# A change to a kernel

A Trainium2 kernel in Tile for eight cores. Each change is traced through the code before it is run; then its result is given, and at the end why.

## The inputs

From the reference program:

~~~python
kernel_name = 'mk_adaln_d1_jaxref_r4_f38356'
_drawn_inputs = setup_float32
def setup_float32(seed: int=0):
    np.random.seed(seed)
    _w = jnp.asarray
    def _L0_attn_setup():
        import jax, jax.numpy as jnp
        import numpy as np
        HEADS = 16
        DIM_HEAD = 64
        SCALE = DIM_HEAD ** (-0.5)
        key = jax.random.key(0)
        k1, k2, k3 = jax.random.split(key, 3)
        B, N, D = (4, 1024, 256)
        inner = HEADS * DIM_HEAD
        x = jax.random.normal(k1, (B, N, D), dtype=jnp.float32)
        w_qkv = jax.random.normal(k2, (D, 3 * inner), dtype=jnp.float32) * D ** (-0.5)
        w_out = jax.random.normal(k3, (inner, D), dtype=jnp.float32) * inner ** (-0.5)
        b_out = jnp.zeros((D,), dtype=jnp.float32)
        return {'x': x, 'w_qkv': w_qkv, 'w_out': w_out, 'b_out': b_out}
    _L0_attn_in = _L0_attn_setup()
    def _L0_ffn_setup():
        import jax, jax.numpy as jnp
        import numpy as np
        B, S, F, E, K = (4, 256, 256, 8, 2)
        H = 4 * F
        key = jax.random.key(0)
        ks = jax.random.split(key, 7)
        def xavier(k, shape):
            fan_in, fan_out = (shape[-2], shape[-1])
            scale = jnp.sqrt(6.0 / (fan_in + fan_out))
            return jax.random.uniform(k, shape, jnp.float32, -scale, scale)
        return {'x': jax.random.normal(ks[0], (B, S, F), jnp.float32), 'Wg': xavier(ks[1], (F, E)), 'bg': jnp.zeros((E,), jnp.float32), 'W1': xavier(ks[2], (E, F, H)), 'b1': jnp.zeros((E, H), jnp.float32), 'W2': xavier(ks[3], (E, H, F)), 'b2': jnp.zeros((E, F), jnp.float32)}
    _L0_ffn_in = _L0_ffn_setup()
    _L0_c = _w((lambda *s: np.random.randn(*s).astype(np.float32) * 0.05)(1, 256))
    _L0_wmod = _w((lambda *s: np.random.randn(*s).astype(np.float32) * 0.05)(256, 6 * 256) * 256 ** (-0.5))
    _d = {'L0_attn_x': _L0_attn_in['x'], 'L0_attn_w_qkv': _L0_attn_in['w_qkv'], 'L0_attn_w_out': _L0_attn_in['w_out'], 'L0_attn_b_out': _L0_attn_in['b_out'], 'L0_ffn_Wg': _L0_ffn_in['Wg'], 'L0_ffn_bg': _L0_ffn_in['bg'], 'L0_ffn_W1': _L0_ffn_in['W1'], 'L0_ffn_b1': _L0_ffn_in['b1'], 'L0_ffn_W2': _L0_ffn_in['W2'], 'L0_ffn_b2': _L0_ffn_in['b2'], 'L0_c': _L0_c, 'L0_wmod': _L0_wmod}
    _x0 = _d['L0_attn_x']
    _d['L0_attn_x'] = jax.random.normal(jax.random.fold_in(jax.random.key(0), 1), (1, 4096, 256), dtype=_x0.dtype)
    del _x0
    return _d
def setup_float32(seed=0):
    import zlib
    import numpy as np
    out = dict(_drawn_inputs(seed))
    spreads = {'L0_attn_b_out': (0.0, 0.32),
     'L0_ffn_bg': (0.0, 0.504),
     'L0_ffn_b1': (0.0, 0.512),
     'L0_ffn_b2': (0.0, 0.417)}
    factors = {}
    for name, (base, spread) in spreads.items():
        noise = np.random.default_rng([zlib.crc32(name.encode()), seed]).standard_normal(out[name].shape)
        drawn = base * np.exp(spread * noise) if base else spread * noise
        out[name] = jnp.asarray(drawn.astype(out[name].dtype))
    for name, factor in factors.items():
        out[name] = (out[name] * factor).astype(out[name].dtype)
    return out
def setup_inputs():
    return {k: jnp.asarray(v).astype(jnp.bfloat16) for k, v in setup_float32(0).items()}
~~~

## The kernel

This version passes the check below.

~~~python
import concourse.bass as bass
import concourse.mybir as mybir
BF = mybir.dt.bfloat16
F32 = mybir.dt.float32
ALU = mybir.AluOpType
ACT = mybir.ActivationFunctionType
AX = mybir.AxisListType
def input_shard_spec():
    return {"L0_attn_x": (None, ("core_a", "core_b", "hbm"), None)}
def kernel(tc, ins, outs):
    nc = tc.nc
    V, S, T, G, SY = nc.vector, nc.scalar, nc.tensor, nc.gpsimd, nc.sync
    x, wqkv, wout, bout = (ins["L0_attn_x"], ins["L0_attn_w_qkv"], ins["L0_attn_w_out"], ins["L0_attn_b_out"])
    Wg, bg, W1, b1, W2, b2 = (ins["L0_ffn_" + k] for k in ("Wg", "bg", "W1", "b1", "W2", "b2"))
    cvec, wmod = ins["L0_c"], ins["L0_wmod"]
    out = outs[0]
    NC = 8
    from contextlib import ExitStack
    es = ExitStack()
    with es:
        P1 = es.enter_context(tc.sbuf_pool(name="const", bufs=1))
        W = es.enter_context(tc.sbuf_pool(name="work", bufs=2))
        def sb(shape, dt, name):
            return P1.tile(shape, dt, name=name)
        x_sb = sb([128, 4, 256], BF, "x_sb")
        SY.dma_start(out=x_sb[:], in_=x[0].rearrange("(c p) d -> p c d", p=128))
        c_sb = sb([2, 128], BF, "c_sb")
        SY.dma_start(out=c_sb[:], in_=cvec[0].rearrange("(k p) -> k p", p=128))
        wm = sb([128, 2, 1536], BF, "wm")
        SY.dma_start(out=wm[:, :, 0:512], in_=wmod[:, 0:512].rearrange("(k p) c -> p k c", p=128))
        wqk = sb([128, 2, 2048], BF, "wqk")
        wq_r = wqkv[:, :].rearrange("(k p) c -> p k c", p=128)
        SY.dma_start(out=wqk[:, :, 0:1024], in_=wq_r[:, :, 0:1024])
        SY.dma_start(out=wqk[:, :, 1024:2048], in_=wq_r[:, :, 1024:2048])
        wv = sb([128, 2, 1024], BF, "wv")
        SY.dma_start(out=wv[:], in_=wq_r[:, :, 2048:3072])
        SY.dma_start(out=wm[:, :, 512:1536], in_=wmod[:, 512:1536].rearrange("(k p) c -> p k c", p=128))
        wo = sb([128, 8, 256], BF, "wo")
        SY.dma_start(out=wo[:], in_=wout[:, :].rearrange("(j p) c -> p j c", p=128))
        bo = sb([1, 256], BF, "bo")
        SY.dma_start(out=bo[:], in_=bout[:].rearrange("(o d) -> o d", o=1))
        wg = sb([128, 2, 8], BF, "wg")
        SY.dma_start(out=wg[:], in_=Wg[:, :].rearrange("(k p) e -> p k e", p=128))
        bgt = sb([1, 8], BF, "bgt")
        SY.dma_start(out=bgt[:], in_=bg[:].rearrange("(o d) -> o d", o=1))
        b1r = sb([64, 128], BF, "b1r")
        SY.dma_start(out=b1r[:], in_=b1[:, :].rearrange("e (c p) -> (e c) p", p=128))
        b2t = sb([8, 256], BF, "b2t")
        SY.dma_start(out=b2t[:], in_=b2[:, :])
        w1, w2 = [], []
        for e in range(8):
            a = sb([128, 2, 1024], BF, f"w1_{e}")
            SY.dma_start(out=a[:], in_=W1[e].rearrange("(k p) h -> p k h", p=128))
            b = sb([128, 8, 256], BF, f"w2_{e}")
            SY.dma_start(out=b[:], in_=W2[e].rearrange("(k p) f -> p k f", p=128))
            w1.append(a)
            w2.append(b)
        ident = sb([128, 128], BF, "ident")
        G.memset(ident[:], 0.0)
        G.affine_select(out=ident[:], in_=ident[:], compare_op=ALU.not_equal, fill=1.0, base=0,
                        pattern=[[-1, 128]], channel_multiplier=1)
        ones_r = sb([1, 128], BF, "ones_r")
        V.memset(ones_r[:], 1.0)
        mhalf = sb([128, 4], F32, "mhalf")
        G.memset(mhalf[:], -0.5)
        def rstd_of(mv, n, name):
            ve = sb([128, n], F32, name + "_ve")
            V.tensor_scalar(out=ve[:], in0=mv, scalar1=1e-5, scalar2=None, op0=ALU.add)
            r = sb([128, n], F32, name + "_r")
            G.tensor_tensor(out=r[:], in0=ve[:], in1=mhalf[:, 0:n], op=ALU.pow)
            return r
        with tc.psum_pool(name="psA", bufs=2) as PA, tc.psum_pool(name="psC", bufs=1) as PC:
            st = sb([128, 4, 6], F32, "st1")
            mv = sb([128, 4, 2], F32, "mv1")
            for c in range(4):
                V.bn_stats(out=st[:, c, :], in_=x_sb[:, c, :])
            for c in range(4):
                V.bn_aggr(out=mv[:, c, :], in_=st[:, c, :])
            r1 = rstd_of(mv[:, :, 1], 4, "ln1")
            xh = sb([128, 4, 256], BF, "xh")
            for c in range(4):
                V.tensor_scalar(out=xh[:, c, :], in0=x_sb[:, c, :], scalar1=mv[:, c, 0:1], scalar2=r1[:, c:c + 1],
                                op0=ALU.subtract, op1=ALU.mult)
            ps = PA.tile([128, 128], BF, name="pt", tag="t", padded_shape=None) if False else PA.tile([128, 1024], BF, name="pt", tag="t")
            T.transpose(ps[:, 0:2], c_sb[:], ident[0:2, 0:2])
            cT = sb([128, 2], F32, "cT")
            V.tensor_copy(out=cT[:], in_=ps[:, 0:2])
            sg = sb([128, 2], F32, "sg")
            S.activation(out=sg[:], in_=cT[:], func=ACT.Exp, scale=-1.0)
            V.tensor_scalar(out=sg[:], in0=sg[:], scalar1=1.0, scalar2=None, op0=ALU.add)
            V.reciprocal(out=sg[:], in_=sg[:])
            sc = sb([128, 2], BF, "sc")
            V.tensor_tensor(out=sc[:], in0=cT[:], in1=sg[:], op=ALU.mult)
            pm = PA.tile([128, 512], F32, name="pm", tag="t")
            for j in range(4):
                for k in range(2):
                    T.matmul(pm[:, j:j + 1], lhsT=wm[:, k, j * 128:(j + 1) * 128], rhs=sc[:, k:k + 1],
                             start=(k == 0), stop=(k == 1))
            modT = sb([128, 4], F32, "modT")
            V.tensor_scalar(out=modT[:, 0:2], in0=pm[:, 0:2], scalar1=0.0, scalar2=None, op0=ALU.add)
            V.tensor_scalar(out=modT[:, 2:4], in0=pm[:, 2:4], scalar1=1.0, scalar2=None, op0=ALU.add)
            hT = sb([128, 2, 512], BF, "hT")
            for k in range(2):
                pt = PA.tile([128, 1024], BF, name="pt", tag="t")
                for c in range(4):
                    T.transpose(pt[:, c * 128:(c + 1) * 128], xh[:, c, k * 128:(k + 1) * 128], ident[:])
                V.tensor_scalar(out=hT[:, k, :], in0=pt[:, 0:512], scalar1=modT[:, 2 + k:3 + k], scalar2=modT[:, k:k + 1],
                                op0=ALU.mult, op1=ALU.add)
            pctx = PC.tile([128, 8, 128], F32, name="pctx")
            qn, ek = [], []
            for c in range(4):
                pq = PA.tile([128, 1024], F32, name="pq", tag="mm")
                for n in range(2):
                    for k in range(2):
                        T.matmul(pq[:, n * 512:(n + 1) * 512], lhsT=hT[:, k, c * 128:(c + 1) * 128],
                                 rhs=wqk[:, k, n * 512:(n + 1) * 512], start=(k == 0), stop=(k == 1))
                eq = W.tile([128, 16, 64], F32, name="eq")
                S.activation(out=eq[:].rearrange("p h d -> p (h d)"), in_=pq[:], func=ACT.Exp, scale=0.125)
                qs = W.tile([128, 16], F32, name="qs")
                V.tensor_reduce(out=qs[:], in_=eq[:], axis=AX.X, op=ALU.add)
                V.reciprocal(out=qs[:], in_=qs[:])
                q_n = W.tile([128, 16, 64], BF, name="q_n")
                V.tensor_tensor(out=q_n[:], in0=eq[:], in1=qs[:].unsqueeze(2).to_broadcast([128, 16, 64]), op=ALU.mult)
                pk = PA.tile([128, 1024], F32, name="pk", tag="mm")
                for n in range(2):
                    for k in range(2):
                        T.matmul(pk[:, n * 512:(n + 1) * 512], lhsT=hT[:, k, c * 128:(c + 1) * 128],
                                 rhs=wqk[:, k, 1024 + n * 512:1024 + (n + 1) * 512], start=(k == 0), stop=(k == 1))
                e_k = W.tile([128, 1024], BF, name="e_k")
                S.activation(out=e_k[:], in_=pk[:], func=ACT.Exp)
                for j in range(8):
                    T.matmul(pctx[:, j, :], lhsT=e_k[:, j * 128:(j + 1) * 128],
                             rhs=q_n[:, 2 * j:2 * j + 2, :].rearrange("p h d -> p (h d)"),
                             start=(c == 0 and j % 4 == 0), stop=(c == 3), skip_group_check=True)
            pay = sb([128, 8, 64], BF, "pay")
            S.activation(out=pay[0:64], in_=pctx[0:64, :, 0:64], func=ACT.Copy)
            V.tensor_copy(out=pay[64:128], in_=pctx[64:128, :, 64:128])
            allc = sb([128, 8, 512], BF, "allc")
            with tc.collective(replica_groups=[list(range(8))], shared_outs=[allc[:]], sems=1) as cc:
                (recv,) = cc.sems
                cc.remote_dma_broadcast_einops(allc[:], pay[:].rearrange("p j d -> p (j d)"), remote_sem=recv, repeat="R p f -> S p R f")
                cc.wait_inc(recv, 16, acquire=[allc[:]])
            vT = sb([128, 8, 512], BF, "vT")
            for j in range(8):
                pv = PA.tile([128, 512], F32, name="pv", tag="t")
                for k in range(2):
                    T.matmul(pv[:], lhsT=wv[:, k, j * 128:(j + 1) * 128], rhs=hT[:, k, :], start=(k == 0), stop=(k == 1))
                if j % 2:
                    V.tensor_copy(out=vT[:, j, :], in_=pv[:])
                else:
                    S.activation(out=vT[:, j, :], in_=pv[:], func=ACT.Copy)
            scb = sb([128, 2, 128], BF, "scb")
            for k in range(2):
                V.tensor_copy(out=scb[:, k, :], in_=sc[:, k:k + 1].to_broadcast([128, 128]))
            gates = []
            for gi, c0 in enumerate((512, 1280)):
                pg = PA.tile([128, 256], F32, name="pg", tag="t")
                for k in range(2):
                    T.matmul(pg[:], lhsT=scb[:, k, :], rhs=wm[:, k, c0:c0 + 256], start=(k == 0), stop=(k == 1))
                sgn = sb([128, 256], F32, f"sgn{gi}")
                V.tensor_scalar(out=sgn[:], in0=pg[:], scalar1=0.0, scalar2=2.0, op0=ALU.is_ge, op1=ALU.mult)
                V.tensor_scalar(out=sgn[:], in0=sgn[:], scalar1=-1.0, scalar2=None, op0=ALU.add)
                mag = sb([128, 256], F32, f"mag{gi}")
                V.tensor_tensor(out=mag[:], in0=sgn[:], in1=pg[:], op=ALU.mult)
                g_ = sb([128, 256], F32, f"gate{gi}")
                V.scalar_tensor_tensor(out=g_[:], in0=mag[:], scalar=0.25, in1=sgn[:], op0=ALU.max, op1=ALU.mult)
                gates.append(g_)
            ga, gb = gates
            pm2 = PA.tile([128, 512], F32, name="pm2", tag="t")
            for jj, j in enumerate((6, 7, 8, 9)):
                for k in range(2):
                    T.matmul(pm2[:, jj:jj + 1], lhsT=wm[:, k, j * 128:(j + 1) * 128], rhs=sc[:, k:k + 1],
                             start=(k == 0), stop=(k == 1))
            modB = sb([128, 4], F32, "modB")
            V.tensor_copy(out=modB[:, 0:2], in_=pm2[:, 0:2])
            V.tensor_scalar(out=modB[:, 2:4], in0=pm2[:, 2:4], scalar1=1.0, scalar2=None, op0=ALU.add)
            wog = sb([128, 8, 256], BF, "wog")
            G.tensor_tensor(out=wog[:], in0=wo[:], in1=ga[:].unsqueeze(1).to_broadcast([128, 8, 256]), op=ALU.mult)
            bog = sb([1, 256], BF, "bog")
            V.tensor_tensor(out=bog[:], in0=bo[:], in1=ga[0:1, :], op=ALU.mult)
            wgm = sb([128, 2, 8], BF, "wgm")
            sbb = sb([128, 2, 128], BF, "sbb")
            for k in range(2):
                V.tensor_scalar(out=wgm[:, k, :], in0=wg[:, k, :], scalar1=modB[:, 2 + k:3 + k], scalar2=None, op0=ALU.mult)
                V.tensor_copy(out=sbb[:, k, :], in_=modB[:, k:k + 1].to_broadcast([128, 128]))
            pbg = PA.tile([128, 512], F32, name="pbg", tag="t")
            for k in range(2):
                T.matmul(pbg[:, 0:8], lhsT=sbb[:, k, :], rhs=wg[:, k, :], start=(k == 0), stop=False)
            T.matmul(pbg[:, 0:8], lhsT=ones_r[:], rhs=bgt[:], start=False, stop=True)
            bgb = sb([128, 8], F32, "bgb")
            V.tensor_copy(out=bgb[:], in_=pbg[:, 0:8])
            pb1 = PA.tile([128, 1024], BF, name="pb1", tag="t")
            T.transpose(pb1[:, 0:64], b1r[:], ident[0:64, 0:64])
            b1T = sb([128, 64], F32, "b1T")
            V.tensor_copy(out=b1T[:], in_=pb1[:, 0:64])
            pcs = PC.tile([128, 512], F32, name="pcs", tag="pctx")
            for r in range(8):
                T.matmul(pcs[:], lhsT=ident[:], rhs=allc[:, r, :], start=(r == 0), stop=(r == 7))
            ks = sb([128, 8], F32, "ks")
            pcs3 = pcs[:].rearrange("p (j d) -> p j d", d=64)
            V.tensor_reduce(out=ks[:], in_=pcs3, axis=AX.X, op=ALU.add)
            V.reciprocal(out=ks[:], in_=ks[:])
            cbd = sb([128, 8, 128], BF, "cbd")
            G.memset(cbd[:], 0.0)
            V.tensor_tensor(out=cbd[0:64, :, 0:64], in0=pcs3[0:64], in1=ks[0:64].unsqueeze(2).to_broadcast([64, 8, 64]), op=ALU.mult)
            V.tensor_tensor(out=cbd[64:128, :, 64:128], in0=pcs3[64:128], in1=ks[64:128].unsqueeze(2).to_broadcast([64, 8, 64]), op=ALU.mult)
            g_sb = sb([128, 8, 256], BF, "g_sb")
            for h in range(2):
                pgm = PA.tile([128, 4, 256], F32, name="pgm", tag="mm")
                for jj in range(4):
                    j = h * 4 + jj
                    T.matmul(pgm[:, jj, :], lhsT=cbd[:, j, :], rhs=wog[:, j, :], start=True, stop=True)
                if h:
                    V.tensor_copy(out=g_sb[:, 4 * h:4 * h + 4, :], in_=pgm[:])
                else:
                    S.activation(out=g_sb[:, 4 * h:4 * h + 4, :], in_=pgm[:], func=ACT.Copy)
            x1 = sb([128, 4, 256], F32, "x1")
            st2 = sb([128, 4, 6], F32, "st2")
            mv2 = sb([128, 4, 2], F32, "mv2")
            for c in range(4):
                pa = PA.tile([128, 512], F32, name="pa", tag="t")
                T.matmul(pa[:, 0:256], lhsT=ones_r[:], rhs=bog[:], start=True, stop=False)
                for j in range(8):
                    T.matmul(pa[:, 0:256], lhsT=vT[:, j, c * 128:(c + 1) * 128], rhs=g_sb[:, j, :], start=False, stop=(j == 7))
                V.tensor_tensor(out=x1[:, c, :], in0=pa[:, 0:256], in1=x_sb[:, c, :], op=ALU.add)
                V.bn_stats(out=st2[:, c, :], in_=x1[:, c, :])
                V.bn_aggr(out=mv2[:, c, :], in_=st2[:, c, :])
            r2 = rstd_of(mv2[:, :, 1], 4, "ln2")
            xh2 = sb([128, 4, 256], BF, "xh2")
            for c in range(4):
                V.tensor_scalar(out=xh2[:, c, :], in0=x1[:, c, :], scalar1=mv2[:, c, 0:1], scalar2=r2[:, c:c + 1],
                                op0=ALU.subtract, op1=ALU.mult)
            xT = sb([128, 2, 512], BF, "xT")
            hT2 = sb([128, 2, 512], BF, "hT2")
            for k in range(2):
                pt = PA.tile([128, 1024], BF, name="pt2", tag="t")
                for c in range(4):
                    T.transpose(pt[:, c * 128:(c + 1) * 128], xh2[:, c, k * 128:(k + 1) * 128], ident[:])
                S.activation(out=xT[:, k, :], in_=pt[:, 0:512], func=ACT.Copy)
                V.tensor_scalar(out=hT2[:, k, :], in0=pt[:, 0:512], scalar1=modB[:, 2 + k:3 + k], scalar2=modB[:, k:k + 1],
                                op0=ALU.mult, op1=ALU.add)
            pl = PA.tile([128, 512], F32, name="pl", tag="t")
            for c in range(4):
                for k in range(2):
                    T.matmul(pl[:, c * 8:(c + 1) * 8], lhsT=xT[:, k, c * 128:(c + 1) * 128], rhs=wgm[:, k, :],
                             start=(k == 0), stop=(k == 1))
            L = sb([128, 4, 8], F32, "L")
            V.tensor_tensor(out=L[:], in0=pl[:, 0:32].rearrange("p (c e) -> p c e", e=8),
                            in1=bgb[:].unsqueeze(1).to_broadcast([128, 4, 8]), op=ALU.add)
            m8 = sb([128, 4, 8], F32, "m8")
            i8 = sb([128, 4, 8], mybir.dt.uint32, "i8")
            for c in range(4):
                V.max(out=m8[:, c, :], in_=L[:, c, :])
            for c in range(4):
                V.max_index(out=i8[:, c, :], in_max=m8[:, c, :], in_values=L[:, c, :])
            dl = sb([128, 4, 8], F32, "dl")
            V.tensor_tensor(out=dl[:], in0=m8[:], in1=m8[:, :, 0:1].to_broadcast([128, 4, 8]), op=ALU.subtract)
            ex = sb([128, 4, 8], F32, "ex")
            S.activation(out=ex[:], in_=dl[:], func=ACT.Exp)
            ssum = sb([128, 4], F32, "ssum")
            V.tensor_reduce(out=ssum[:], in_=ex[:], axis=AX.X, op=ALU.add)
            den = sb([128, 4], F32, "den")
            V.tensor_tensor(out=den[:], in0=ex[:, :, 0], in1=ex[:, :, 1], op=ALU.add)
            V.scalar_tensor_tensor(out=den[:], in0=ssum[:], scalar=1e-8, in1=den[:], op0=ALU.mult, op1=ALU.add)
            V.reciprocal(out=den[:], in_=den[:])
            sel2 = sb([128, 4, 2], F32, "sel2")
            V.tensor_tensor(out=sel2[:], in0=ex[:, :, 0:2], in1=den[:].unsqueeze(2).to_broadcast([128, 4, 2]), op=ALU.mult)
            iof = sb([128, 4, 2], F32, "iof")
            V.tensor_copy(out=iof[:], in_=i8[:, :, 0:2])
            iota8 = sb([128, 8], F32, "iota8")
            G.iota(iota8[:], pattern=[[1, 8]], base=0, channel_multiplier=0, allow_small_or_imprecise_dtypes=True)
            oh = sb([128, 2, 4, 8], F32, "oh")
            sel = sb([128, 4, 8], F32, "sel")
            selb = sb([128, 4, 8], BF, "selb")
            tmp = sb([128, 4, 8], F32, "tmp")
            for i in range(2):
                V.tensor_tensor(out=oh[:, i], in0=iota8[:].unsqueeze(1).to_broadcast([128, 4, 8]),
                                in1=iof[:, :, i:i + 1].to_broadcast([128, 4, 8]), op=ALU.is_equal)
            V.tensor_tensor(out=sel[:], in0=oh[:, 0], in1=sel2[:, :, 0:1].to_broadcast([128, 4, 8]), op=ALU.mult)
            V.tensor_tensor(out=tmp[:], in0=oh[:, 1], in1=sel2[:, :, 1:2].to_broadcast([128, 4, 8]), op=ALU.mult)
            V.tensor_tensor(out=sel[:], in0=sel[:], in1=tmp[:], op=ALU.add)
            V.tensor_copy(out=selb[:], in_=sel[:])
            selT = sb([8, 512], BF, "selT")
            psl = PA.tile([128, 1024], BF, name="psl", tag="t")
            for c in range(4):
                T.transpose(psl[0:8, c * 128:(c + 1) * 128], selb[:, c, :], ident[:])
            V.tensor_copy(out=selT[:], in_=psl[0:8, 0:512])
        acc = sb([128, 4, 256], F32, "acc")
        y = sb([128, 4, 256], BF, "y")
        with tc.psum_pool(name="psH", bufs=4) as PH, tc.psum_pool(name="psY", bufs=1) as PY:
            pb2 = PY.tile([128, 4, 256], F32, name="pb2", tag="y")
            for c in range(4):
                T.matmul(pb2[:, c, :], lhsT=selT[:, c * 128:(c + 1) * 128], rhs=b2t[:], start=True, stop=True)
            V.tensor_copy(out=acc[:], in_=pb2[:])
            for e in range(8):
                gl = W.tile([128, 8, 512], BF, name="gl")
                for m in range(8):
                    ph = PH.tile([128, 512], F32, name="ph")
                    for k in range(2):
                        T.matmul(ph[:], lhsT=w1[e][:, k, m * 128:(m + 1) * 128], rhs=hT2[:, k, :], start=(k == 0), stop=(k == 1))
                    S.activation(out=gl[:, m, :], in_=ph[:], func=ACT.Gelu_apprx_tanh, bias=b1T[:, e * 8 + m:e * 8 + m + 1])
                py = PY.tile([128, 4, 256], F32, name="py", tag="y")
                for c in range(4):
                    for m in range(8):
                        T.matmul(py[:, c, :], lhsT=gl[:, m, c * 128:(c + 1) * 128], rhs=w2[e][:, m, :], start=(m == 0), stop=(m == 7))
                for c in range(4):
                    V.scalar_tensor_tensor(out=acc[:, c, :], in0=py[:, c, :], scalar=sel[:, c, e:e + 1], in1=acc[:, c, :],
                                           op0=ALU.mult, op1=ALU.add)
            for c in range(4):
                V.tensor_tensor(out=acc[:, c, :], in0=acc[:, c, :], in1=gb[:], op=ALU.mult)
                V.tensor_tensor(out=y[:, c, :], in0=acc[:, c, :], in1=x1[:, c, :], op=ALU.add)
            ally = sb([128, 8, 4, 256], BF, "ally")
            with tc.collective(replica_groups=[list(range(8))], shared_outs=[ally[:]], sems=1) as cc:
                (recv,) = cc.sems
                cc.remote_dma_broadcast_einops(ally[:].rearrange("p r c d -> p r (c d)"), y[:].rearrange("p c d -> p (c d)"),
                                               remote_sem=recv, repeat="R p f -> S p R f")
                cc.wait_inc(recv, 16, acquire=[ally[:]])
            SY.dma_start(out=out[0].rearrange("(r c p) d -> p (r c) d", c=4, p=128), in_=ally[:].rearrange("p r c d -> p (r c) d"))
~~~

## The check

Each version is built for the chip and then run in the instruction-level simulator with its race detector on. The run must end, and the outputs must be finite and agree with the reference within bounds. A version can fail by a data race, a semaphore race, a deadlock, NaN or inf, wrong values, a read of memory that it has not written, or a refusal by the build. The simulator fills memory that was never written with NaN and refuses most reads of bytes that still belong to an earlier tile. Tile gives a tile its slot at its first write; tiles of one tag take their slots in the order in which the code first writes them, while other ready work may be reordered; a deadlock over slots is found when the kernel is built.

## Change 1, to the kernel above

~~~diff
--- before.py
+++ after.py
@@ -19,23 +19,27 @@
     es = ExitStack()
     with es:
         P1 = es.enter_context(tc.sbuf_pool(name="const", bufs=1))
-        W = es.enter_context(tc.sbuf_pool(name="work", bufs=2))
+        es2 = ExitStack()
+        E1 = es2.enter_context(tc.sbuf_pool(name="early", bufs=1))
+        E2 = es2.enter_context(tc.sbuf_pool(name="earlyw", bufs=2))
         def sb(shape, dt, name):
             return P1.tile(shape, dt, name=name)
+        def eb(shape, dt, name):
+            return E1.tile(shape, dt, name=name)
         x_sb = sb([128, 4, 256], BF, "x_sb")
         SY.dma_start(out=x_sb[:], in_=x[0].rearrange("(c p) d -> p c d", p=128))
         c_sb = sb([2, 128], BF, "c_sb")
         SY.dma_start(out=c_sb[:], in_=cvec[0].rearrange("(k p) -> k p", p=128))
-        wm = sb([128, 2, 1536], BF, "wm")
+        wm = eb([128, 2, 1536], BF, "wm")
         SY.dma_start(out=wm[:, :, 0:512], in_=wmod[:, 0:512].rearrange("(k p) c -> p k c", p=128))
-        wqk = sb([128, 2, 2048], BF, "wqk")
+        wqk = eb([128, 2, 2048], BF, "wqk")
         wq_r = wqkv[:, :].rearrange("(k p) c -> p k c", p=128)
         SY.dma_start(out=wqk[:, :, 0:1024], in_=wq_r[:, :, 0:1024])
         SY.dma_start(out=wqk[:, :, 1024:2048], in_=wq_r[:, :, 1024:2048])
-        wv = sb([128, 2, 1024], BF, "wv")
+        wv = eb([128, 2, 1024], BF, "wv")
         SY.dma_start(out=wv[:], in_=wq_r[:, :, 2048:3072])
         SY.dma_start(out=wm[:, :, 512:1536], in_=wmod[:, 512:1536].rearrange("(k p) c -> p k c", p=128))
-        wo = sb([128, 8, 256], BF, "wo")
+        wo = eb([128, 8, 256], BF, "wo")
         SY.dma_start(out=wo[:], in_=wout[:, :].rearrange("(j p) c -> p j c", p=128))
         bo = sb([1, 256], BF, "bo")
         SY.dma_start(out=bo[:], in_=bout[:].rearrange("(o d) -> o d", o=1))
@@ -48,11 +52,13 @@
         b2t = sb([8, 256], BF, "b2t")
         SY.dma_start(out=b2t[:], in_=b2[:, :])
         w1, w2 = [], []
+        late = []
         for e in range(8):
             a = sb([128, 2, 1024], BF, f"w1_{e}")
-            SY.dma_start(out=a[:], in_=W1[e].rearrange("(k p) h -> p k h", p=128))
             b = sb([128, 8, 256], BF, f"w2_{e}")
-            SY.dma_start(out=b[:], in_=W2[e].rearrange("(k p) f -> p k f", p=128))
+            if e < 3:
+                SY.dma_start(out=a[:], in_=W1[e].rearrange("(k p) h -> p k h", p=128))
+                SY.dma_start(out=b[:], in_=W2[e].rearrange("(k p) f -> p k f", p=128))
             w1.append(a)
             w2.append(b)
         ident = sb([128, 128], BF, "ident")
@@ -61,6 +67,14 @@
                         pattern=[[-1, 128]], channel_multiplier=1)
         ones_r = sb([1, 128], BF, "ones_r")
         V.memset(ones_r[:], 1.0)
+        onesq = sb([128, 128], BF, "onesq")
+        G.memset(onesq[:], 1.0)
+        tri = sb([128, 128], BF, "tri")
+        G.affine_select(out=tri[:], in_=onesq[:], compare_op=ALU.is_gt, fill=0.0, base=0, pattern=[[1, 128]], channel_multiplier=-1)
+        ones8 = sb([128, 8], F32, "ones8")
+        G.memset(ones8[:], 1.0)
+        iotaf = sb([128, 1024], mybir.dt.float16, "iotaf")
+        G.iota(iotaf[:], pattern=[[1, 1024]], base=0, channel_multiplier=0, allow_small_or_imprecise_dtypes=True)
         mhalf = sb([128, 4], F32, "mhalf")
         G.memset(mhalf[:], -0.5)
         def rstd_of(mv, n, name):
@@ -77,7 +91,7 @@
             for c in range(4):
                 V.bn_aggr(out=mv[:, c, :], in_=st[:, c, :])
             r1 = rstd_of(mv[:, :, 1], 4, "ln1")
-            xh = sb([128, 4, 256], BF, "xh")
+            xh = eb([128, 4, 256], BF, "xh")
             for c in range(4):
                 V.tensor_scalar(out=xh[:, c, :], in0=x_sb[:, c, :], scalar1=mv[:, c, 0:1], scalar2=r1[:, c:c + 1],
                                 op0=ALU.subtract, op1=ALU.mult)
@@ -99,7 +113,7 @@
             modT = sb([128, 4], F32, "modT")
             V.tensor_scalar(out=modT[:, 0:2], in0=pm[:, 0:2], scalar1=0.0, scalar2=None, op0=ALU.add)
             V.tensor_scalar(out=modT[:, 2:4], in0=pm[:, 2:4], scalar1=1.0, scalar2=None, op0=ALU.add)
-            hT = sb([128, 2, 512], BF, "hT")
+            hT = eb([128, 2, 512], BF, "hT")
             for k in range(2):
                 pt = PA.tile([128, 1024], BF, name="pt", tag="t")
                 for c in range(4):
@@ -114,33 +128,33 @@
                     for k in range(2):
                         T.matmul(pq[:, n * 512:(n + 1) * 512], lhsT=hT[:, k, c * 128:(c + 1) * 128],
                                  rhs=wqk[:, k, n * 512:(n + 1) * 512], start=(k == 0), stop=(k == 1))
-                eq = W.tile([128, 16, 64], F32, name="eq")
+                eq = E2.tile([128, 16, 64], F32, name="eq")
                 S.activation(out=eq[:].rearrange("p h d -> p (h d)"), in_=pq[:], func=ACT.Exp, scale=0.125)
-                qs = W.tile([128, 16], F32, name="qs")
+                qs = E2.tile([128, 16], F32, name="qs")
                 V.tensor_reduce(out=qs[:], in_=eq[:], axis=AX.X, op=ALU.add)
                 V.reciprocal(out=qs[:], in_=qs[:])
-                q_n = W.tile([128, 16, 64], BF, name="q_n")
+                q_n = E2.tile([128, 16, 64], BF, name="q_n")
                 V.tensor_tensor(out=q_n[:], in0=eq[:], in1=qs[:].unsqueeze(2).to_broadcast([128, 16, 64]), op=ALU.mult)
                 pk = PA.tile([128, 1024], F32, name="pk", tag="mm")
                 for n in range(2):
                     for k in range(2):
                         T.matmul(pk[:, n * 512:(n + 1) * 512], lhsT=hT[:, k, c * 128:(c + 1) * 128],
                                  rhs=wqk[:, k, 1024 + n * 512:1024 + (n + 1) * 512], start=(k == 0), stop=(k == 1))
-                e_k = W.tile([128, 1024], BF, name="e_k")
+                e_k = E2.tile([128, 1024], BF, name="e_k")
                 S.activation(out=e_k[:], in_=pk[:], func=ACT.Exp)
                 for j in range(8):
                     T.matmul(pctx[:, j, :], lhsT=e_k[:, j * 128:(j + 1) * 128],
                              rhs=q_n[:, 2 * j:2 * j + 2, :].rearrange("p h d -> p (h d)"),
                              start=(c == 0 and j % 4 == 0), stop=(c == 3), skip_group_check=True)
-            pay = sb([128, 8, 64], BF, "pay")
+            pay = eb([128, 8, 64], BF, "pay")
             S.activation(out=pay[0:64], in_=pctx[0:64, :, 0:64], func=ACT.Copy)
             V.tensor_copy(out=pay[64:128], in_=pctx[64:128, :, 64:128])
-            allc = sb([128, 8, 512], BF, "allc")
+            allc = eb([128, 8, 512], BF, "allc")
             with tc.collective(replica_groups=[list(range(8))], shared_outs=[allc[:]], sems=1) as cc:
                 (recv,) = cc.sems
                 cc.remote_dma_broadcast_einops(allc[:], pay[:].rearrange("p j d -> p (j d)"), remote_sem=recv, repeat="R p f -> S p R f")
                 cc.wait_inc(recv, 16, acquire=[allc[:]])
-            vT = sb([128, 8, 512], BF, "vT")
+            vT = eb([128, 8, 512], BF, "vT")
             for j in range(8):
                 pv = PA.tile([128, 512], F32, name="pv", tag="t")
                 for k in range(2):
@@ -174,10 +188,12 @@
             modB = sb([128, 4], F32, "modB")
             V.tensor_copy(out=modB[:, 0:2], in_=pm2[:, 0:2])
             V.tensor_scalar(out=modB[:, 2:4], in0=pm2[:, 2:4], scalar1=1.0, scalar2=None, op0=ALU.add)
-            wog = sb([128, 8, 256], BF, "wog")
+            wog = eb([128, 8, 256], BF, "wog")
             G.tensor_tensor(out=wog[:], in0=wo[:], in1=ga[:].unsqueeze(1).to_broadcast([128, 8, 256]), op=ALU.mult)
             bog = sb([1, 256], BF, "bog")
             V.tensor_tensor(out=bog[:], in0=bo[:], in1=ga[0:1, :], op=ALU.mult)
+            b2g = sb([8, 256], BF, "b2g")
+            V.tensor_tensor(out=b2g[:], in0=b2t[:], in1=gb[0:8, :], op=ALU.mult)
             wgm = sb([128, 2, 8], BF, "wgm")
             sbb = sb([128, 2, 128], BF, "sbb")
             for k in range(2):
@@ -198,13 +214,17 @@
                 T.matmul(pcs[:], lhsT=ident[:], rhs=allc[:, r, :], start=(r == 0), stop=(r == 7))
             ks = sb([128, 8], F32, "ks")
             pcs3 = pcs[:].rearrange("p (j d) -> p j d", d=64)
-            V.tensor_reduce(out=ks[:], in_=pcs3, axis=AX.X, op=ALU.add)
+            arrived = V.tensor_reduce(out=ks[:], in_=pcs3, axis=AX.X, op=ALU.add)
+            for e in range(3, 8):
+                for d in (SY.dma_start(out=w1[e][:], in_=W1[e].rearrange("(k p) h -> p k h", p=128)),
+                          SY.dma_start(out=w2[e][:], in_=W2[e].rearrange("(k p) f -> p k f", p=128))):
+                    tc.add_manual_dep(d.ins, arrived.ins.name, mybir.DependencyInfo(mybir.DependencyClass.Sync, mybir.DependencyReason.DATA), reason="late")
             V.reciprocal(out=ks[:], in_=ks[:])
-            cbd = sb([128, 8, 128], BF, "cbd")
+            cbd = eb([128, 8, 128], BF, "cbd")
             G.memset(cbd[:], 0.0)
             V.tensor_tensor(out=cbd[0:64, :, 0:64], in0=pcs3[0:64], in1=ks[0:64].unsqueeze(2).to_broadcast([64, 8, 64]), op=ALU.mult)
             V.tensor_tensor(out=cbd[64:128, :, 64:128], in0=pcs3[64:128], in1=ks[64:128].unsqueeze(2).to_broadcast([64, 8, 64]), op=ALU.mult)
-            g_sb = sb([128, 8, 256], BF, "g_sb")
+            g_sb = eb([128, 8, 256], BF, "g_sb")
             for h in range(2):
                 pgm = PA.tile([128, 4, 256], F32, name="pgm", tag="mm")
                 for jj in range(4):
@@ -230,15 +250,12 @@
             for c in range(4):
                 V.tensor_scalar(out=xh2[:, c, :], in0=x1[:, c, :], scalar1=mv2[:, c, 0:1], scalar2=r2[:, c:c + 1],
                                 op0=ALU.subtract, op1=ALU.mult)
-            xT = sb([128, 2, 512], BF, "xT")
-            hT2 = sb([128, 2, 512], BF, "hT2")
+            xT = eb([128, 2, 512], BF, "xT")
             for k in range(2):
                 pt = PA.tile([128, 1024], BF, name="pt2", tag="t")
                 for c in range(4):
                     T.transpose(pt[:, c * 128:(c + 1) * 128], xh2[:, c, k * 128:(k + 1) * 128], ident[:])
                 S.activation(out=xT[:, k, :], in_=pt[:, 0:512], func=ACT.Copy)
-                V.tensor_scalar(out=hT2[:, k, :], in0=pt[:, 0:512], scalar1=modB[:, 2 + k:3 + k], scalar2=modB[:, k:k + 1],
-                                op0=ALU.mult, op1=ALU.add)
             pl = PA.tile([128, 512], F32, name="pl", tag="t")
             for c in range(4):
                 for k in range(2):
@@ -285,34 +302,141 @@
             for c in range(4):
                 T.transpose(psl[0:8, c * 128:(c + 1) * 128], selb[:, c, :], ident[:])
             V.tensor_copy(out=selT[:], in_=psl[0:8, 0:512])
-        acc = sb([128, 4, 256], F32, "acc")
+            mask = sb([128, 4, 8], BF, "mask")
+            V.tensor_tensor(out=mask[:], in0=oh[:, 0], in1=oh[:, 1], op=ALU.add)
+            pr = PA.tile([128, 512], F32, name="pr", tag="t")
+            prk = pr[:, 0:32].rearrange("p (c e) -> p c e", e=8)
+            T.matmul(pr[:, 0:32], lhsT=tri[:], rhs=mask[:].rearrange("p c e -> p (c e)"), start=True, stop=False, skip_group_check=True)
+            for c in range(3):
+                T.matmul(prk[:, c + 1:4, :], lhsT=onesq[:], rhs=mask[:, c:c + 1, :].to_broadcast([128, 3 - c, 8]), start=False, stop=(c == 2), skip_group_check=True)
+            pcn = PA.tile([128, 512], F32, name="pcn", tag="t")
+            for c in range(4):
+                T.matmul(pcn[:, 0:8], lhsT=onesq[:], rhs=mask[:, c, :], start=(c == 0), stop=(c == 3))
+            cnt_i = sb([128, 16], mybir.dt.int32, "cnt_i")
+            V.tensor_scalar(out=cnt_i[:, 0:8], in0=pcn[:, 0:8], scalar1=1.0, scalar2=None, op0=ALU.max)
+            cnt = sb([128, 8], F32, "cnt")
+            V.tensor_copy(out=cnt[:], in_=pcn[:, 0:8])
+            cinc = sb([128, 8], F32, "cinc")
+            V.tensor_tensor_scan(out=cinc[:], data0=ones8[:], data1=cnt[:], initial=0.0, op0=ALU.mult, op1=ALU.add)
+            offs = sb([128, 8], F32, "offs")
+            V.tensor_tensor(out=offs[:], in0=cinc[:], in1=cnt[:], op=ALU.subtract)
+            V.tensor_copy(out=cnt_i[:, 8:16], in_=offs[:])
+            posm = sb([128, 4, 8], F32, "posm")
+            V.tensor_scalar(out=posm[:], in0=mask[:], scalar1=-4096.0, scalar2=4096.0, op0=ALU.mult, op1=ALU.add)
+            V.tensor_tensor(out=posm[:], in0=posm[:], in1=prk, op=ALU.add)
+            rk = sb([128, 4, 8], F32, "rk")
+            V.tensor_tensor(out=rk[:], in0=prk, in1=offs[:].unsqueeze(1).to_broadcast([128, 4, 8]), op=ALU.add)
+            pp8 = sb([128, 2, 4, 8], F32, "pp8")
+            for i in range(2):
+                V.tensor_tensor(out=pp8[:, i], in0=oh[:, i], in1=rk[:], op=ALU.mult)
+            ppos = sb([128, 2, 4], F32, "ppos")
+            V.tensor_reduce(out=ppos[:], in_=pp8[:], axis=AX.X, op=ALU.add)
+        NS = mybir.DependencyInfo(mybir.DependencyClass.NoSync, mybir.DependencyReason.DATA)
+        ET = mybir.EngineType
+        _, nreg = nc.values_load_multi_w_load_instructions(cnt_i[0:1, 0:8], engines=[ET.PE, ET.Activation, ET.DVE], min_val=1, max_val=512,
+                                                          skip_runtime_bounds_check_because="a count of 512 tokens clamped to at least 1")
+        _, oreg = nc.values_load_multi_w_load_instructions(cnt_i[0:1, 8:16], engines=[ET.DVE], min_val=0, max_val=1024,
+                                                          skip_runtime_bounds_check_because="a prefix of counts that add up to 1024")
+        moves = {}
+        for eng in (V, T, S):
+            for e0 in (0, 4):
+                mvs = eng.move_shape([eng.shape_register(e0 + i) for i in range(4)], [[(1, nreg[e0 + i])] for i in range(4)])
+                for i in range(4):
+                    moves[eng.engine, e0 + i] = mvs
+        def dyn(eng, e, ap):
+            return ap.shape_from_register(eng.shape_register(e))
+        def after_move(eng, e, inst):
+            tc.add_manual_dep(inst.ins, moves[eng.engine, e].ins.name, NS, reason="shape register")
+        es2.close()
+        W = es.enter_context(tc.sbuf_pool(name="work", bufs=2))
+        F1 = es.enter_context(tc.sbuf_pool(name="ffn", bufs=1))
+        def sb(shape, dt, name):
+            return F1.tile(shape, dt, name=name)
+        YT = sb([128, 2, 1536], BF, "YT")
+        Pm = {}
+        GT = sb([128, 8, 512], BF, "GT")
+        Yp = sb([128, 8, 256], BF, "Yp")
         y = sb([128, 4, 256], BF, "y")
-        with tc.psum_pool(name="psH", bufs=4) as PH, tc.psum_pool(name="psY", bufs=1) as PY:
-            pb2 = PY.tile([128, 4, 256], F32, name="pb2", tag="y")
-            for c in range(4):
-                T.matmul(pb2[:, c, :], lhsT=selT[:, c * 128:(c + 1) * 128], rhs=b2t[:], start=True, stop=True)
-            V.tensor_copy(out=acc[:], in_=pb2[:])
+        with tc.psum_pool(name="psF", bufs=1) as PF:
+            X, gl = {}, {}
+            def build_p(e):
+                Pm[e] = W.tile([128, 4, 512], BF, name="Pm", bufs=3)
+                for c in range(4):
+                    i = V.tensor_scalar(out=dyn(V, e, Pm[e][:, c, :]), in0=dyn(V, e, iotaf[:, 0:512]), scalar1=posm[:, c, e:e + 1], scalar2=None, op0=ALU.is_equal)
+                    after_move(V, e, i)
+            def gather(e):
+                gx = PF.tile([128, 2, 512], F32, name="gx", tag="gx", bufs=1)
+                X[e] = W.tile([128, 2, 512], BF, name="X", bufs=3)
+                for k in range(2):
+                    for c in range(4):
+                        i = T.matmul(dyn(T, e, gx[:, k, :]), lhsT=xh2[:, c, k * 128:(k + 1) * 128], rhs=dyn(T, e, Pm[e][:, c, :]), start=(c == 0), stop=(c == 3))
+                        after_move(T, e, i)
+                    i = V.tensor_scalar(out=dyn(V, e, X[e][:, k, :]), in0=dyn(V, e, gx[:, k, :]), scalar1=modB[:, 2 + k:3 + k], scalar2=modB[:, k:k + 1], op0=ALU.mult, op1=ALU.add)
+                    after_move(V, e, i)
+            def layer1(e):
+                gl[e] = W.tile([128, 8, 512], BF, name="gl", bufs=2)
+                for m in range(8):
+                    ph = PF.tile([128, 512], F32, name="ph", tag="ph", bufs=3)
+                    for k in range(2):
+                        i = T.matmul(dyn(T, e, ph[:]), lhsT=w1[e][:, k, m * 128:(m + 1) * 128], rhs=dyn(T, e, X[e][:, k, :]), start=(k == 0), stop=(k == 1))
+                        after_move(T, e, i)
+                    i = S.activation(out=dyn(S, e, gl[e][:, m, :]), in_=dyn(S, e, ph[:]), func=ACT.Gelu_apprx_tanh, bias=b1T[:, e * 8 + m:e * 8 + m + 1])
+                    after_move(S, e, i)
+            def layer2(e):
+                py = PF.tile([128, 2, 512], F32, name="py", tag="py", bufs=1)
+                for f in range(2):
+                    for m in range(8):
+                        i = T.matmul(dyn(T, e, py[:, f, :]), lhsT=w2[e][:, m, f * 128:(f + 1) * 128], rhs=dyn(T, e, gl[e][:, m, :]), start=(m == 0), stop=(m == 7))
+                        after_move(T, e, i)
+                V.tensor_copy(out=YT[:, :, bass.ds(oreg[e], 512)], in_=py[:])
+            Gm = {}
+            def build_g(c):
+                ga_ = W.tile([128, 1024], BF, name="ga_")
+                gb_ = W.tile([128, 1024], BF, name="gb_")
+                V.tensor_scalar(out=ga_[:], in0=iotaf[:], scalar1=ppos[:, 0, c:c + 1], scalar2=sel2[:, c, 0:1], op0=ALU.is_equal, op1=ALU.mult)
+                V.tensor_scalar(out=gb_[:], in0=iotaf[:], scalar1=ppos[:, 1, c:c + 1], scalar2=sel2[:, c, 1:2], op0=ALU.is_equal, op1=ALU.mult)
+                Gm[c] = sb([128, 1024], BF, f"Gm{c}")
+                V.tensor_tensor(out=Gm[c][:], in0=ga_[:], in1=gb_[:], op=ALU.add)
+            def trans_g(h):
+                tr = PF.tile([128, 2, 512], BF, name="tr", tag="tr", bufs=1)
+                for bb in range(2):
+                    for c in range(4):
+                        b = 2 * h + bb
+                        T.transpose(tr[:, bb, c * 128:(c + 1) * 128], Gm[c][:, b * 128:(b + 1) * 128], ident[:])
+                V.tensor_copy(out=GT[:, 2 * h:2 * h + 2, :], in_=tr[:])
+            build_p(0)
+            gather(0)
+            build_p(1)
+            gather(1)
+            layer1(0)
             for e in range(8):
-                gl = W.tile([128, 8, 512], BF, name="gl")
-                for m in range(8):
-                    ph = PH.tile([128, 512], F32, name="ph")
-                    for k in range(2):
-                        T.matmul(ph[:], lhsT=w1[e][:, k, m * 128:(m + 1) * 128], rhs=hT2[:, k, :], start=(k == 0), stop=(k == 1))
-                    S.activation(out=gl[:, m, :], in_=ph[:], func=ACT.Gelu_apprx_tanh, bias=b1T[:, e * 8 + m:e * 8 + m + 1])
-                py = PY.tile([128, 4, 256], F32, name="py", tag="y")
+                if e + 2 < 8:
+                    build_p(e + 2)
+                    gather(e + 2)
+                if e + 1 < 8:
+                    layer1(e + 1)
+                layer2(e)
+                if e < 4:
+                    build_g(e)
+                else:
+                    trans_g(e - 4)
+            for h in range(2):
+                tr = PF.tile([128, 4, 256], BF, name="tr", tag="tr", bufs=1)
+                for bb in range(4):
+                    for f in range(2):
+                        b = 4 * h + bb
+                        T.transpose(tr[:, bb, f * 128:(f + 1) * 128], YT[:, f, b * 128:(b + 1) * 128], ident[:])
+                V.tensor_tensor(out=Yp[:, 4 * h:4 * h + 4, :], in0=tr[:], in1=gb[:].unsqueeze(1).to_broadcast([128, 4, 256]), op=ALU.mult)
+            ally = sb([128, 4, 8, 256], BF, "ally")
+            out_r = out[0].rearrange("(r c p) d -> p c r d", c=4, p=128)
+            with tc.collective(replica_groups=[list(range(8))], shared_outs=[ally[:]], sems=4) as cc:
                 for c in range(4):
-                    for m in range(8):
-                        T.matmul(py[:, c, :], lhsT=gl[:, m, c * 128:(c + 1) * 128], rhs=w2[e][:, m, :], start=(m == 0), stop=(m == 7))
+                    po = PF.tile([128, 512], F32, name="po", tag="ph", bufs=3)
+                    T.matmul(po[:, 0:256], lhsT=selT[:, c * 128:(c + 1) * 128], rhs=b2g[:], start=True, stop=False)
+                    for b in range(8):
+                        T.matmul(po[:, 0:256], lhsT=GT[:, b, c * 128:(c + 1) * 128], rhs=Yp[:, b, :], start=False, stop=(b == 7))
+                    V.tensor_tensor(out=y[:, c, :], in0=po[:, 0:256], in1=x1[:, c, :], op=ALU.add)
+                    cc.remote_dma_broadcast_einops(ally[:, c], y[:, c, :], remote_sem=cc.sems[c], repeat="R p f -> S p R f")
                 for c in range(4):
-                    V.scalar_tensor_tensor(out=acc[:, c, :], in0=py[:, c, :], scalar=sel[:, c, e:e + 1], in1=acc[:, c, :],
-                                           op0=ALU.mult, op1=ALU.add)
-            for c in range(4):
-                V.tensor_tensor(out=acc[:, c, :], in0=acc[:, c, :], in1=gb[:], op=ALU.mult)
-                V.tensor_tensor(out=y[:, c, :], in0=acc[:, c, :], in1=x1[:, c, :], op=ALU.add)
-            ally = sb([128, 8, 4, 256], BF, "ally")
-            with tc.collective(replica_groups=[list(range(8))], shared_outs=[ally[:]], sems=1) as cc:
-                (recv,) = cc.sems
-                cc.remote_dma_broadcast_einops(ally[:].rearrange("p r c d -> p r (c d)"), y[:].rearrange("p c d -> p (c d)"),
-                                               remote_sem=recv, repeat="R p f -> S p R f")
-                cc.wait_inc(recv, 16, acquire=[ally[:]])
-            SY.dma_start(out=out[0].rearrange("(r c p) d -> p (r c) d", c=4, p=128), in_=ally[:].rearrange("p r c d -> p (r c) d"))
+                    cc.wait_inc(cc.sems[c], 16, acquire=[ally[:, c]])
+                    SY.dma_start(out=out_r[:, c], in_=ally[:, c])
~~~

### Trace

1. The hunks in diff order.
 - Pools: `work` moves later. `early` (bufs 1) and `earlyw` (bufs 2) open on `es2`.
 - `wm`, `wqk`, `wv`, `wo`, `xh`, `hT`, `pay`, `allc`, `vT`, `wog`, `cbd`, `g_sb` and `xT` go to `early`. `eq`, `qs`, `q_n` and `e_k` go to `earlyw`.
 - Weights: loads for experts 3..7 move behind `arrived`.
 - New constants: `onesq`, `tri`, `ones8`, `iotaf`. New `b2g`. `hT2` and `acc` are gone.
 - Routing: `mask`, `pr`, `pcn`, `cnt_i`, `cinc`, `offs`, `posm`, `rk`, `ppos`.
 - Registers: `nreg`, `oreg`, and shape registers on three engines.
 - FFN: rewritten as gather, layer 1, layer 2 with register-sized shapes, in pool `psF` (tags gx, ph, py, tr).
 - Output: `ally` becomes [128, 4, 8, 256], with four sends on four semaphores.

2. Late weights. Does any consumer read `w1[3]` before it is written? `tc.add_manual_dep(d.ins, arrived.ins.name, ...)` makes each load follow the reduce of `pcs`. That reduce depends on `allc`, and nothing on that path needs w1[3..7]. There is no cycle, and the layer matmuls follow the loads by ordinary tile dependencies.

3. SBUF space. The `const` pool is roughly 88 KiB (w1 and w2 are 64 KiB of it). `early` is about 55 KiB and `earlyw` about 16 KiB, so the first phase is near 160 KiB. Later, `work` holds Pm 12, X 6, gl 16 and ga_/gb_ 8 KiB, and `ffn` about 44 KiB, so the total is near 175 KiB. Both stand well below the usable 208 KiB.

4. `es2.close()`. Is anything in `early` read afterwards? The later code reads `xh2`, `x1`, `modB`, `gb`, `iotaf`, `posm`, `ppos`, `sel2`, `b2g`, `selT`, `b1T`, `w1`, `w2` and `ident`. `sb` created all of these in `const`, because `sb` is redefined only after the close. `gb` is `gate1` and is in `const` too. No moved name is read late.

5. Ranks. `tri` keeps 1 where f - p > 0, so `lhsT=tri` gives token f the count of selected p < f. The added matmuls for c = 0, 1, 2 write chunks 1..3, 2..3 and 3, each adding the totals of chunk c. With `start=True` first over all 32 columns, every bit is set before the additions. The middle trip c=1 has rhs [128, 2, 8] against output [128, 2, 8]. Ranks are at most 511.

6. `posm` is 4096 - 4096·mask + rank, so selected entries hold the rank and the others at least 4096. `iotaf` in fp16 holds 0..1023 exactly, since integers up to 2048 are exact there. `rk` adds `offs`, and `ppos` picks the entry by one-hot. Each of the VectorE instructions on `prk` has one PSUM input, which the Trainium skill's PSUM page allows.

7. PSUM in the first pool. `psl`, `pr` and `pcn` share tag "t" with two slots. `pcn` takes `psl`'s slot, which is free after the copy to `selT`. `pr` stays live until `rk`, and no later "t" tile appears. There is no slot cycle.

8. Registers. `cnt_i[:, 0:8]` holds max(count, 1) and `[:, 8:16]` the prefix sums. The counts add up to 4·128·2 = 1024 over eight experts, so the mean is 128. For `bass.ds(oreg[e], 512)` the end is at most 1024 + 512 = 1536, the width of `YT`. In bounds. Register e is written once per engine, and `after_move` ties each use behind its move on the same engine. Whether eight shape registers exist is in code not printed.

9. PSUM in the second pool: gx is 2 × 512 fp32 (two banks), ph three banks, py two, tr one. The total is eight banks. The earlier pools also took eight: "t" 2 × 1, "mm" 2 × 2, pctx 2. So every bank of `psF` lies where `psA` or `psC` tiles stood.

10. Follow the dynamic widths for e=0 with n0 = `nreg[0]`, around 128.
 - `build_p(0)` writes `Pm[0][:, c, 0:n0]`.
 - `gather(0)` reads those columns, writes `gx[:, k, 0:n0]`, and VectorE reads the same n0 columns into `X[0][:, k, 0:n0]`.
 - `layer1(0)` reads `X[0][:, k, 0:n0]`, writes `ph[:, 0:n0]`, and the Gelu reads `dyn(S, e, ph[:])` into `gl[0][:, m, 0:n0]`.

 Reader and writer use the same count at every one of these places.

11. `layer2(0)`. Does the reader match the writer here? The writer is `T.matmul(dyn(T, e, py[:, f, :]), ...)`, which writes columns 0..n0-1 of each of the two banks. The reader is `V.tensor_copy(out=YT[:, :, bass.ds(oreg[e], 512)], in_=py[:])`, with no `dyn` on `in_`. It reads 512 columns of both halves. Unless n0 is 512, columns n0..511 are read.

12. Who wrote those columns under `py`? The tile is created in `layer2`, tag "py", bufs=1, and its only writers are these matmuls. No memset touches it. A start matmul clears written bits over the bank but leaves the bytes unwritten by it as they were, so no data is put there. By step 9 the bytes hold what an earlier `psA` or `psC` tile left, or NaN if never written. n0 = 512 would need every token of the core to choose expert 0. With random x and Wg that does not occur, and for several experts at once it cannot.

13. Would the surplus harm the values? Expert e+1 starts its copy at offs[e+1] = offs[e] + count, so the surplus is overwritten in order, and the last one falls at or beyond column 1024, which the transposes (b up to 7) do not read. The numbers could therefore come out right on a chip. The simulator, however, refuses the read itself: these bytes still belong to an earlier tile when the first copy runs.

14. The remaining places. `build_g` and `trans_g`: `Gm[c]` for c = 0..3 exists before `trans_g(0)` at e=4, and GT rows 0..7 are filled by e=7. The two last `tr` tiles read `YT` columns 0..1023 only. `po` shares tag "ph", and each tile is drained by the add into `y`.

15. Output. `cc.sems[c]` receives one broadcast per sender, and `wait_inc(cc.sems[c], 16, acquire=[ally[:, c]])` stands before the store of chunk c. The form matches one send per semaphore. `out_r[:, c]` is [p, r, d], matching `ally[:, c]`. No shared semaphore between chunks.

16. Weighing. The routing arithmetic, space, slots and collectives close. The static read of `py` against its register-sized write does not, and it is met at the first `layer2`, on every schedule and every core. NaN in `YT` would be only a secondary form, and overwritten. The forecast is a refused read of PSUM bytes that `py` never wrote. The remaining doubt is whether the ownership check treats the whole tile as claimed by the first write.

Verdict before the run: it reads memory that it has not written, or goes out of bounds (chance of passing: 14 in 100).

### Result

The version read memory that it had not written, or went out of bounds.

~~~text
concourse.bass_interp.WorkerFailure: Worker process crashed during simulation: 1 (exit code 1), 2 (exit code 1), 3 (exit code 1), 4 (exit code 1), 5 (exit code 1), 6 (exit code 1), 7 (exit code 1), 8 (exit code 1)
Worker 1 raised RuntimeError: Attempt to read data for psum tensor py_823 (id: 59) accessed memory that's potentially conflicting with
- pcs_434 (line 212, id: 27)
- pgm_467 (line 229, id: 29)
(The other workers' errors are in this exception's `raised`, and on stderr.)
~~~

## Trying a fix

Steps 11 to 13 found it: py_823 is read whole by `in_=py[:]`, while its matmuls write n0 columns per bank; pcs_434 and pgm_467 own the rest. One `py`, zeroed once, supplies owned finite bytes and keeps the dynamic matmuls. The other dynamic tiles are read with matching `dyn`.

~~~diff
--- before.py
+++ after.py
@@ -359,4 +359,6 @@
         y = sb([128, 4, 256], BF, "y")
         with tc.psum_pool(name="psF", bufs=1) as PF:
+            py = PF.tile([128, 2, 512], F32, name="py", tag="py", bufs=1)
+            V.memset(py[:], 0.0)
             X, gl = {}, {}
             def build_p(e):
@@ -384,5 +386,4 @@
                     after_move(S, e, i)
             def layer2(e):
-                py = PF.tile([128, 2, 512], F32, name="py", tag="py", bufs=1)
                 for f in range(2):
                     for m in range(8):
~~~

The memset claims both banks before the first copy, and later experts leave finite surplus that the next copy overwrites or that lies at or beyond column 1024. A start matmul clears written bits, not the zeros. PSUM stays at eight banks, and with one slot before there is no new slot cycle. The main doubt is a second fault hidden behind the first copy: the register-offset write to `YT`, the later transposes or the four sends. Chance of passing: 80 in 100.

The patched version passed the check.

The run confirms that writing the full width under `py` ends the refusal, and that no second fault stops the check; the patched version was not run on a chip. The patch cures the undefined read by a real write, though no value used later changes. It gives up a fresh `py` per expert, while the matmuls keep their register sizes. A `dyn` on both sides of the `YT` copy would be another place to mend; it is untested.

## Why change 1 failed

The deciding rule is the check's refusal of a read of bytes that still belong to an earlier tile. Before the change every PSUM drain read only columns that its own tile's matmuls or transposes had written in full.

The surplus copied into `YT` is overwritten below column 1024 and is not read from there on. The code therefore says that a chip would give right values without the repair too (not run).

The trace in hindsight. The forecast was right and by the real cause: steps 11 and 12 decided it, and step 13 rightly saw that the surplus is overwritten.

Step 12 is false in "for several experts at once it cannot": `mask` selects two experts per token, so two experts can both hold 512, since 512 + 512 = 1024. This does not touch the finding, as the other six then use the clamped 1 column.

Step 16's doubt is settled: the partial matmul writes did not claim the rest of the tile. Step 8 left the number of shape registers to unprinted code; the patched version keeps those lines and passes. Step 10's "around 128" is only a mean.

To carry over. When a change makes the writes of a tile register-sized, check that no reader of that tile reaches past the bytes written under its name, for example by giving it the same register size, or that something has first written all that the reader covers under that tile's name.
